# Accumulator evacuation moved to ScalarE with per-bank hand-back to TensorE, and the between-layer work respread over four bodies

A Trainium2 kernel in raw Bass, reviewed for correctness before it was run.

## The reference

~~~python
import numpy as np
import jax
import jax.numpy as jnp
def _softmax(x, axis=-1):
    return jax.nn.softmax(x, axis=axis)
def _gelu(x):
    return jax.nn.gelu(x, approximate=True)
def _silu(x):
    return jax.nn.silu(x)
def _sigmoid(x):
    return jax.nn.sigmoid(x)
def _layernorm(x, axis=-1, eps=1e-05):
    m = jnp.mean(x, axis=axis, keepdims=True)
    v = jnp.var(x, axis=axis, keepdims=True)
    return (x - m) / jnp.sqrt(v + eps)
def _scatter_add(tgt, idx, src, axis=0):
    return tgt.at[idx].add(src)
def _segment_sum(src, seg, n):
    return jax.ops.segment_sum(src, seg, n)
kernel_name = 'mk_adj_preln_d2_adj_r2_6bac71'
def setup_inputs(seed: int=0):
    np.random.seed(seed)
    _w = jnp.asarray
    def _rec_inputs():
        import jax
        import jax.numpy as jnp
        _gk = jax.random.key(seed)
        x = -0.000929 + 1 * jax.random.normal(jax.random.fold_in(_gk, 1), (8192, 128), jnp.float32)
        _a = jax.random.bernoulli(jax.random.fold_in(_gk, 2), 0.000976562, (8192, 8192))
        adj = _a.astype(jnp.int32)
        return (x, adj)
    x, adj = _rec_inputs()
    def _L0_gnn_setup():
        import jax, jax.numpy as jnp
        import numpy as np
        N = 4096
        IN_F = 128
        OUT_F = 128
        ALPHA = 0.2
        NEG_INF = -9000000000000000.0
        key = jax.random.key(seed)
        k1, k2, k3, k4 = jax.random.split(key, 4)
        h = jax.random.normal(k1, (N, IN_F), dtype=jnp.float32)
        adj = jax.random.randint(k2, (N, N), 0, 2, dtype=jnp.int32)
        W = jax.random.normal(k3, (IN_F, OUT_F), dtype=jnp.float32) * (1.0 / np.sqrt(IN_F))
        limit = 1.414 * np.sqrt(6.0 / (2 * OUT_F + 1))
        a = jax.random.uniform(k4, (2 * OUT_F, 1), dtype=jnp.float32, minval=-limit, maxval=limit)
        return {'h': h, 'adj': adj, 'W': W, 'a': a}
    _L0_gnn_all = _L0_gnn_setup()
    _L0_gnn_in = {k: v for k, v in _L0_gnn_all.items() if k in ('W', 'a')}
    del _L0_gnn_all
    def _L1_gnn_setup():
        import jax, jax.numpy as jnp
        import numpy as np
        ALPHA = 0.2
        NEG_INF = -9000000000000000.0
        key = jax.random.key(seed)
        k1, k2, k3, k4 = jax.random.split(key, 4)
        N, F_IN, F_OUT = (4096, 128, 128)
        h = jax.random.normal(k1, (N, F_IN), dtype=jnp.float32)
        adj = jax.random.randint(k2, (N, N), 0, 2, dtype=jnp.int32)
        W = jax.random.normal(k3, (F_IN, F_OUT), dtype=jnp.float32) * (1.414 / np.sqrt(F_IN))
        a = jax.random.normal(k4, (2 * F_OUT, 1), dtype=jnp.float32) * (1.414 / np.sqrt(2 * F_OUT))
        return {'h': h, 'adj': adj, 'W': W, 'a': a}
    _L1_gnn_all = _L1_gnn_setup()
    _L1_gnn_in = {k: v for k, v in _L1_gnn_all.items() if k in ('W', 'a')}
    del _L1_gnn_all
    return {'x': x, 'adj': adj, 'L0_gnn_W': _L0_gnn_in['W'], 'L0_gnn_a': _L0_gnn_in['a'], 'L1_gnn_W': _L1_gnn_in['W'], 'L1_gnn_a': _L1_gnn_in['a']}
def reference(x, adj, L0_gnn_W, L0_gnn_a, L1_gnn_W, L1_gnn_a):
    import jax
    import jax.numpy as jnp
    def _L0_gnn_ref(h, adj, W, a):
        import jax, jax.numpy as jnp
        import numpy as np
        N = 4096
        IN_F = 128
        OUT_F = 128
        ALPHA = 0.2
        NEG_INF = -9000000000000000.0
        Wh = h @ W
        a1 = a[:OUT_F, 0]
        a2 = a[OUT_F:, 0]
        s1 = Wh @ a1
        s2 = Wh @ a2
        e = jax.nn.leaky_relu(s1[:, None] + s2[None, :], negative_slope=ALPHA)
        masked = jnp.where(adj > 0, e, NEG_INF)
        attention = jax.nn.softmax(masked, axis=1)
        h_prime = attention @ Wh
        return jax.nn.elu(h_prime)
    def _L1_gnn_ref(h, adj, W, a):
        import jax, jax.numpy as jnp
        import numpy as np
        ALPHA = 0.2
        NEG_INF = -9000000000000000.0
        Wh = h @ W
        F_out = W.shape[1]
        e_src = Wh @ a[:F_out, 0]
        e_dst = Wh @ a[F_out:, 0]
        e = jax.nn.leaky_relu(e_src[:, None] + e_dst[None, :], negative_slope=ALPHA)
        attention = jax.nn.softmax(jnp.where(adj > 0, e, NEG_INF), axis=1)
        h_prime = attention @ Wh
        return h_prime
    h = jnp.maximum(_layernorm(x, axis=-1), 0.0)
    x = x + _L0_gnn_ref(h, adj, L0_gnn_W, L0_gnn_a)
    h = jnp.maximum(_layernorm(x, axis=-1), 0.0)
    x = x + _L1_gnn_ref(h, adj, L1_gnn_W, L1_gnn_a)
    return x
_drawn_inputs = setup_inputs
def setup_inputs(seed=0):
    import zlib
    import numpy as np
    out = dict(_drawn_inputs(seed))
    spreads = {}
    factors = {}
    for name, (base, spread) in spreads.items():
        noise = np.random.default_rng([zlib.crc32(name.encode()), seed]).standard_normal(out[name].shape)
        drawn = base * np.exp(spread * noise) if base else spread * noise
        out[name] = jnp.asarray(drawn.astype(out[name].dtype))
    for name, factor in factors.items():
        out[name] = (out[name] * factor).astype(out[name].dtype)
    return out
~~~

## The kernel before

This version passed the check below.

~~~python
from contextlib import ExitStack
import concourse.bass as bass
from concourse import mybir
ALU = mybir.AluOpType
ACT = mybir.ActivationFunctionType
AX_X = mybir.AxisListType.X
F32 = mybir.dt.float32
BF16 = mybir.dt.bfloat16
I8 = mybir.dt.int8
I32 = mybir.dt.int32
P = 128
SLOPE = 0.2
EPS = 1e-5
def gat_two_layers(nc, x, adj, w0, a0, w1, a1, out):
    N, F = x.shape
    NT = N // P
    BT = 8
    BI = BT * P
    NB = NT // BT
    CT = 4
    CJ = CT * P
    BODY = 2 * CT
    NCC = NT // BODY
    EARLY = 3
    GW = F + 1
    PW = F + 2
    PER_BANK = 3
    BANKS = 3
    SLOTS = BANKS * PER_BANK
    PAIRS = BODY // 2
    AHEAD = 2
    PR = 4
    HR = BT // 2
    UNITS = NT // HR
    ONE = -64
    TINY = 2.0 ** -100
    ctx = ExitStack()
    with ctx:
        def sb(name, shape, dt=F32):
            return ctx.enter_context(nc.sbuf_tensor(name, shape, dt))
        def sem(name):
            return ctx.enter_context(nc.semaphore(name))
        g_sb = [sb(f"g{l}_sb", [P, NT, PW]) for l in range(2)]
        q_sb = sb("q_sb", [P, N])
        x_all = q_sb[:, :].rearrange("p (t f) -> p t f", f=F)
        adj_sb = sb("adj_sb", [P, 4, HR, CJ], I32)
        row_sb = sb("row_sb", [P, 2, BT, CJ // 2], BF16)
        col_sb = sb("col_sb", [P, 2, CT // 2, BI], BF16)
        p_sb = sb("p_sb", [P, PR, BI])
        hp = sb("hp", [P, SLOTS, F])
        xb = sb("xb", [P, BT, F])
        xn = sb("xn", [P, BT, F])
        ex = sb("ex", [P, BT, F])
        rl = sb("rl", [P, BT, F])
        hid = sb("hid", [P, 2, HR, F])
        hT = sb("hT", [P, 2, HR * P])
        rec = sb("rec", [P, SLOTS])
        bn = sb("bn", [P, 2 * BT, 6])
        mv = sb("mv", [P, 2 * BT, 2])
        ve = sb("ve", [P, 2 * BT])
        rstd = sb("rstd", [P, 2 * BT])
        eps_t = sb("eps_t", [P, BT])
        mhalf = sb("mhalf", [P, BT])
        t_sb = sb("t_sb", [P, NT])
        f_sb = sb("f_sb", [P, NT])
        qc_sb = sb("qc_sb", [P, NT])
        qT_sb = sb("qT_sb", [NT, P])
        wa = sb("wa", [P, 2, PW])
        w_T = sb("w_T", [P, P])
        a_sb = sb("a_sb", [P, 2, 2])
        ident = sb("ident", [P, P])
        ident16 = sb("ident16", [P, P], BF16)
        ones = sb("ones", [P, P])
        tiny16 = sb("tiny16", [P, P], BF16)
        hsum = sb("hsum", [P, UNITS])
        hs = sb("hs", [P, 1])
        hs_rep = sb("hs_rep", [P, P])
        mean_v = sb("mean_v", [P, GW])
        m_hi = sb("m_hi", [P, GW], BF16)
        m_mid = sb("m_mid", [P, GW], BF16)
        rest1 = sb("rest1", [P, GW])
        rest2 = sb("rest2", [P, GW])
        mean16 = sb("mean16", [P, PER_BANK, GW], BF16)
        mx = sb("mx", [P, 4])
        psum = ctx.enter_context(nc.psum_tensor("psum", [P, 8, 512], F32))
        bank = [psum[:, i, :] for i in range(8)]
        pt = [bank[3].bitcast(BF16), bank[4].bitcast(BF16)]
        PROJECTION_BANKS = [(5, 6, 7), (2, 3, 4)]
        SETS = [2, 1]
        mask_dram = nc.dram_tensor("mask_cols", [NB, NCC * 2, P, CT // 2 * BI], BF16, kind="Internal").ap()
        x1_dram = nc.dram_tensor("x1_rows", [NB, P, BT, F], F32, kind="Internal").ap()
        q_dram = [nc.dram_tensor(f"q_row{l}", [NT, P], F32, kind="Internal").ap() for l in range(2)]
        def acc_tile(r):
            return bank[r // PER_BANK][:, (r % PER_BANK) * GW:(r % PER_BANK) * GW + GW]
        L = range(2)
        x_first, x_rest, w_in = sem("x_first"), sem("x_rest"), sem("w_in")
        const_ready, half_ready, col_zeroed = sem("const_ready"), sem("half_ready"), sem("col_zeroed")
        wprep_pe, wprep_sb = sem("wprep_pe"), sem("wprep_sb")
        adj_in = [sem(f"adj_in{i}") for i in range(4)]
        converted = sem("converted")
        transposed = sem("transposed")
        evacuated = sem("evacuated")
        stored = [sem(f"stored{i}") for i in range(2)]
        mask_in = [sem(f"mask_in{i}") for i in range(2)]
        p_ready = [sem(f"p_ready{l}") for l in L]
        p_used = [sem(f"p_used{l}") for l in L]
        rec_done = [sem(f"rec_done{l}") for l in L]
        acc_saved = [sem(f"acc_saved{l}") for l in L]
        xb_in = [sem(f"xb_in{l}") for l in L]
        elu_s, elu_v, xn_ready = sem("elu_s"), sem("elu_v"), [sem(f"xn_ready{l}") for l in L]
        xn_out = [sem(f"xn_out{l}") for l in L]
        xn_free = [sem(f"xn_free{l}") for l in L]
        stats_v = [sem(f"stats_v{l}") for l in L]
        parts_seen = sem("parts_seen")
        stats_done = [sem(f"stats_done{l}") for l in L]
        eps_added = [sem(f"eps_added{l}") for l in L]
        rstd_ready = [sem(f"rstd_ready{l}") for l in L]
        hid_ready = [sem(f"hid_ready{l}") for l in L]
        ht_pe = [sem(f"ht_pe{l}") for l in L]
        ht_ready = [sem(f"ht_ready{l}") for l in L]
        wh_ready = [sem(f"wh_ready{l}") for l in L]
        wh_copied = [sem(f"wh_copied{l}") for l in L]
        mx_v, mx_pe = [sem(f"mx_v{l}") for l in L], [sem(f"mx_pe{l}") for l in L]
        hs_v = [sem(f"hs_v{l}") for l in L]
        exps = [sem(f"exps{l}") for l in L]
        q_v = [sem(f"q_v{l}") for l in L]
        q_pe = [sem(f"q_pe{l}") for l in L]
        q_out, q_first, q_rest = ([sem(f"{n}{l}") for l in L] for n in ("q_out", "q_first", "q_rest"))
        f_placed = [sem(f"f_placed{l}") for l in L]
        g_ready = [sem(f"g_ready{l}") for l in L]
        mean_s = [sem(f"mean_s{l}") for l in L]
        ADJ_SLOTS, ROW_SLOT_PAIRS, PT_SLOTS, COL_SLOTS, HID_SLOTS = 4, CT // 2, 2, BODY, 2
        x_v = x.rearrange("(b m p s) f -> b p m (s f)", p=P, s=2, m=BT // 2)
        xt_v = x.rearrange("(m p s) f -> p m (s f)", p=P, s=2)
        out_v = out.rearrange("(b m p s) f -> b p m (s f)", p=P, s=2, m=BT // 2)
        adj_v = adj.rearrange("(b h m p s) (c j) -> b h m p s c j", p=P, s=2, m=HR // 2, h=2, c=NCC * 2)
        def in_pairs(rows):
            return rows.rearrange("p (m s) f -> p m (s f)", s=2)
        block = ctx.enter_context(nc.Block())
        @block.sync
        def _(sp):
            FIRST = 2 * BT
            sp.dma_start(in_pairs(x_all[:, 0:FIRST, :]), xt_v[:, 0:FIRST // 2, :]).then_inc(x_first, 16)
            for l, (w, a) in enumerate(((w0, a0), (w1, a1))):
                sp.dma_start(wa[:, l, 0:F], w).then_inc(w_in, 16)
                with nc.allow_non_contiguous_dma(reason="256 score weights, once"):
                    sp.dma_start(a_sb[:, l, :], a.rearrange("(k f) o -> f (k o)", k=2)).then_inc(w_in, 16)
            sp.dma_start(in_pairs(x_all[:, FIRST:NT, :]), xt_v[:, FIRST // 2:NT // 2, :]).then_inc(x_rest, 16)
            with sp.Fori(0, NB) as ib:
                with sp.Fori(0, NCC) as cc:
                    body = ib * NCC + cc
                    for slot in range(ADJ_SLOTS):
                        ch, half = slot // 2, slot % 2
                        sp.wait_ge(converted, body * 4 + slot + 1)
                        for m in range(HR // 2):
                            src = adj_v[bass.ds(ib, 1), half, m, :, :, bass.ds(cc * 2 + ch, 1), :]
                            sp.dma_start(adj_sb[:, slot, 2 * m:2 * m + 2, :], src.rearrange("a p s c j -> p (a s) (c j)")).then_inc(adj_in[slot], 16)
            for slot in range(2):
                sp.wait_ge(converted, NB * NCC * 4 + slot + 1)
                for m in range(HR // 2):
                    sp.dma_start(adj_sb[:, slot, 2 * m:2 * m + 2, :], adj_v[0, slot, m, :, :, 0, :]).then_inc(adj_in[slot], 16)
            for ch in range(2):
                sp.wait_ge(stored[ch], 16 * (NB * NCC + 1))
            sp.wait_ge(p_ready[0], NB * NT + COL_SLOTS)
            sp.wait_ge(evacuated, NB * NT // 2 + AHEAD + PT_SLOTS)
            with sp.Fori(0, NB) as ib:
                with sp.Fori(0, NCC) as cc:
                    body = ib * NCC + cc
                    for ch in range(2):
                        sp.wait_ge(p_ready[1], body * BODY + ch * CT + CT)
                        src = mask_dram[bass.ds(ib, 1), bass.ds(cc * 2 + ch, 1), :, :]
                        sp.dma_start(col_sb[:, ch, :, :], src.rearrange("a c p (d i) -> p (a c d) i", d=CT // 2)).then_inc(mask_in[ch], 16)
        @block.gpsimd
        def _(pool):
            nc.gpsimd.memset(eps_t[:, :], EPS).then_inc(half_ready, 1)
            nc.gpsimd.memset(mhalf[:, :], -0.5).then_inc(half_ready, 1)
            nc.gpsimd.memset(ident[:, :], 0.0).then_inc(const_ready, 1)
            nc.gpsimd.memset(ones[:, :], 1.0).then_inc(const_ready, 1)
            nc.gpsimd.memset(tiny16[:, :], ONE * TINY).then_inc(const_ready, 1)
            pool.wait_ge(half_ready, 2)
            pool.wait_ge(const_ready, 3)
            nc.gpsimd.affine_select(out=ident[:, :], in_=ident[:, :], compare_op=ALU.not_equal, fill=1.0, base=0,
                                    pattern=[[-1, P]], channel_multiplier=1).then_inc(const_ready, 1)
            pool.wait_ge(const_ready, 4)
            nc.gpsimd.tensor_copy(ident16[:, :], ident[:, :]).then_inc(const_ready, 1)
            pool.sem_inc(xn_free[0], 1)
            def inverse_deviation(l, side, count):
                s = slice(side * BT, side * BT + BT)
                pool.wait_ge(stats_done[l], count)
                nc.gpsimd.tensor_tensor(ve[:, s], mv[:, s, 1:2].rearrange("p t o -> p (t o)"), eps_t[:, :], ALU.add).then_inc(eps_added[l], 1)
                pool.wait_ge(eps_added[l], count)
                nc.gpsimd.tensor_tensor(rstd[:, s], ve[:, s], mhalf[:, :], ALU.pow).then_inc(rstd_ready[l], 1)
            def spread_q(l):
                pool.wait_ge(q_v[l], 2)
                pool.dma_start(q_dram[l], qT_sb[:, :]).then_inc(q_out[l], 16)
                pool.wait_ge(q_out[l], 16)
                row = q_dram[l].rearrange("t p -> (t p)")
                pool.dma_start(q_sb[:, 0:BI], row[0:BI].partition_broadcast(P)).then_inc(q_first[l], 16)
                if NB > 1:
                    pool.dma_start(q_sb[:, BI:N], row[BI:N].partition_broadcast(P)).then_inc(q_rest[l], 16)
            with pool.Fori(0, NB // 2) as pair:
                for side in range(2):
                    inverse_deviation(0, side, pair * 2 + side + 1)
            spread_q(0)
            with pool.Fori(0, NB) as e:
                pool.dma_start(in_pairs(xb[:, :, :]), x_v[bass.ds(e, 1)].rearrange("a p m f -> p (a m) f")).then_inc(xb_in[0], 16)
                inverse_deviation(1, 0, e + 1)
                pool.dma_start(x1_dram[bass.ds(e, 1)].rearrange("a p t f -> p (a t) f"), xn[:, :, :]).then_inc(xn_out[0], 16)
                pool.wait_ge(xn_out[0], e * 16 + 16)
                pool.sem_inc(xn_free[0], 1)
            spread_q(1)
        @block.scalar
        def _(act):
            act.sem_inc(evacuated, PT_SLOTS)
            for l in L:
                act.sem_inc(ht_ready[l], SETS[l])
                act.sem_inc(wh_copied[l], SETS[l])
            for l in L:
                act.wait_ge(wprep_pe, 2 * l + 1)
                nc.scalar.activation(w_T[:, :], bank[0][:, 0:P], ACT.Copy).then_inc(wprep_sb, 1)
                act.wait_ge(wprep_pe, 2 * l + 2)
                nc.scalar.activation(wa[:, l, F:PW], bank[1][:, 0:2], ACT.Copy).then_inc(wprep_sb, 1)
            def relu_half(l, unit, half, banks):
                act.wait_ge(ht_pe[l], unit + 1 + HID_SLOTS)
                act.wait_ge(wh_ready[l], unit + 1)
                nc.scalar.activation(hT[:, half, :], bank[banks[0]], ACT.Relu,
                                     accum_out=hsum[:, bass.ds(unit, 1)]).then_inc(ht_ready[l], 1)
            def copy_projection(l, unit, banks):
                act.wait_ge(wh_ready[l], unit + 1 + 2)
                g = g_sb[l]
                nc.scalar.activation(g[:, bass.ds(unit * HR, 3), :], bank[banks[1]][:, 0:3 * PW].rearrange("p (t w) -> p t w", w=PW), ACT.Copy)
                nc.scalar.activation(g[:, bass.ds(unit * HR + 3, 1), :], bank[banks[2]][:, 0:PW].rearrange("p (t w) -> p t w", w=PW),
                                     ACT.Copy).then_inc(wh_copied[l], 1)
            def exponentials(l):
                s1 = g_sb[l][:, :, F:F + 1].rearrange("p t o -> p (t o)")
                s2 = g_sb[l][:, :, F + 1:PW].rearrange("p t o -> p (t o)")
                act.wait_ge(mx_v[l], 4)
                nc.scalar.activation(qc_sb[:, :], s1, ACT.Exp, bias=mx[:, 2:3], scale=-(1 - SLOPE)).then_inc(exps[l], 1)
                nc.scalar.activation(f_sb[:, :], s2, ACT.Exp, bias=mx[:, 3:4], scale=SLOPE).then_inc(exps[l], 1)
                nc.scalar.activation(t_sb[:, :], s2, ACT.Exp, bias=mx[:, 2:3], scale=1 - SLOPE).then_inc(exps[l], 1)
            with act.Fori(0, NB // 2) as pair:
                for k in range(4):
                    relu_half(0, pair * 4 + k, k % 2, PROJECTION_BANKS[k % 2])
                    if k:
                        copy_projection(0, pair * 4 + k - 1, PROJECTION_BANKS[(k - 1) % 2])
                copy_projection(0, pair * 4 + 3, PROJECTION_BANKS[1])
            exponentials(0)
            act.wait_ge(col_zeroed, 1)
            for ch in range(2):
                act.dma_start(mask_dram[NB - 1, 2 * NCC - 2 + ch], col_sb[:, ch, :, :].rearrange("p d i -> p (d i)")).then_inc(stored[ch], 16)
            def evacuate(q, pair):
                act.wait_ge(transposed, pair + 1 + ROW_SLOT_PAIRS)
                act.wait_ge(p_ready[0], pair * 2 + 2)
                nc.scalar.activation(col_sb[:, q // 2, q % 2, :], pt[q % 2], ACT.Copy).then_inc(evacuated, 1)
            def store(ch, ib, cc, pairs_done):
                act.wait_ge(evacuated, pairs_done + PT_SLOTS)
                dst = mask_dram[bass.ds(ib, 1), bass.ds(cc * 2 + ch, 1), :, :].rearrange("a c p w -> p (a c w)")
                act.dma_start(dst, col_sb[:, ch, :, :].rearrange("p d i -> p (d i)")).then_inc(stored[ch], 16)
            def elu_parts(e, part):
                act.wait_ge(acc_saved[0], e + 1)
                o, fn = ((ex, ACT.Exp), (rl, ACT.Relu))[part]
                nc.scalar.activation(o[:, :, :], hp[:, 0:BT, :], fn).then_inc(elu_s, 1)
            def masks_out(ib, cc, early=None):
                body = ib * NCC + cc
                for k in range(BODY):
                    if k % CT == 0:
                        act.wait_ge(stored[k // CT], body * 16 + 16)
                    if k % 2 == 0:
                        evacuate(k // 2, body * PAIRS + k // 2)
                    if k == CT:
                        store(0, ib, cc, body * PAIRS + PAIRS // 2)
                    if early is not None:
                        at, e = early * BODY + k, ib - 1
                        if at == 4 or at == 5:
                            elu_parts(e, at - 4)
                        if at == 16 or at == 20:
                            relu_half(1, e * 2 + (at - 16) // 4, (at - 16) // 4, PROJECTION_BANKS[0])
                        if at == 19 or at == 23:
                            copy_projection(1, e * 2 + (at - 19) // 4, PROJECTION_BANKS[0])
                store(1, ib, cc, body * PAIRS + PAIRS)
            with act.Fori(0, NCC) as cc:
                masks_out(0, cc)
            with act.Fori(1, NB) as ib:
                for j in range(EARLY):
                    masks_out(ib, j, early=j)
                with act.Fori(EARLY, NCC) as cc:
                    masks_out(ib, cc)
            act.wait_ge(stored[0], 16 * (NB * NCC + 1))
            for q in range(AHEAD):
                evacuate(q, NB * NCC * PAIRS + q)
            e = NB - 1
            for part in range(2):
                elu_parts(e, part)
            for half in range(2):
                relu_half(1, e * 2 + half, half, PROJECTION_BANKS[0])
                copy_projection(1, e * 2 + half, PROJECTION_BANKS[0])
            exponentials(1)
            act.wait_ge(xn_out[0], 16 * NB)
            act.sem_inc(xn_free[1], 1)
            act.dma_start(xb[:, :, :], x1_dram[0]).then_inc(xb_in[1], 16)
            with act.Fori(0, NB - 1) as e:
                act.wait_ge(xn_ready[1], e + 1)
                act.dma_start(out_v[bass.ds(e, 1)].rearrange("a p m f -> p (a m) f"), in_pairs(xn[:, :, :])).then_inc(xn_out[1], 16)
                act.dma_start(xb[:, :, :], x1_dram[bass.ds(e + 1, 1)].rearrange("a p t f -> p (a t) f")).then_inc(xb_in[1], 16)
                act.wait_ge(xn_out[1], e * 16 + 16)
                act.sem_inc(xn_free[1], 1)
            act.wait_ge(xn_ready[1], NB)
            act.dma_start(out_v[NB - 1], in_pairs(xn[:, :, :])).then_inc(xn_out[1], 16)
            act.wait_ge(xn_out[1], 16 * NB)
        @block.vector
        def _(dve):
            nc.vector.memset(col_sb[:, :, :, :].bitcast(F32), 0.0).then_inc(col_zeroed, 1)
            dve.sem_inc(converted, ADJ_SLOTS)
            for l in L:
                dve.sem_inc(p_ready[l], COL_SLOTS)
            def statistics(l, src, side, count):
                for t in range(BT):
                    ins = nc.vector.bn_stats(bn[:, side * BT + t, :], src(t))
                ins.then_inc(stats_v[l], 1)
                dve.wait_ge(stats_v[l], count)
                dve.sem_inc(parts_seen, 1)
                for t in range(BT):
                    ins = nc.vector.bn_aggr(mv[:, side * BT + t, :], bn[:, side * BT + t, :])
                ins.then_inc(stats_done[l], 1)
            def normalise(l, src, side, half, unit):
                dve.wait_ge(ht_pe[l], unit + 1)
                for t in range(HR):
                    i = side * BT + half * HR + t
                    ins = nc.vector.tensor_scalar(hid[:, half, t, :], src(half * HR + t), mv[:, i, 0:1], rstd[:, i:i + 1],
                                                  ALU.subtract, ALU.mult)
                ins.then_inc(hid_ready[l], 1)
            def convert(slot, value, chunk_free=None):
                dve.wait_ge(adj_in[slot], value)
                if chunk_free is not None:
                    dve.wait_ge(transposed, chunk_free)
                half = slot % 2
                nc.vector.tensor_scalar(row_sb[:, slot // 2, half * HR:(half + 1) * HR, :].bitcast(I8), adj_sb[:, slot, :, :], 0, ONE,
                                        ALU.is_gt, ALU.mult).then_inc(converted, 1)
            def scale_operands(l):
                g = g_sb[l]
                s2 = g[:, :, F + 1:PW].rearrange("p t o -> p (t o)")
                dve.wait_ge(wh_copied[l], UNITS + SETS[l])
                nc.vector.tensor_reduce(mx[:, 0:1], s2, AX_X, ALU.max).then_inc(mx_v[l], 1)
                nc.vector.tensor_reduce(hs[:, :], hsum[:, :], AX_X, ALU.add).then_inc(hs_v[l], 1)
                dve.wait_ge(mx_pe[l], 1)
                nc.vector.tensor_reduce(mx[0:1, 1:2], bank[7][0:1, 0:P], AX_X, ALU.max).then_inc(mx_v[l], 1)
                dve.wait_ge(mx_pe[l], 2)
                nc.vector.tensor_scalar(mx[:, 2:3], bank[6][:, 0:1], -(1 - SLOPE), None, ALU.mult).then_inc(mx_v[l], 1)
                nc.vector.tensor_scalar(mx[:, 3:4], bank[6][:, 0:1], -SLOPE, None, ALU.mult).then_inc(mx_v[l], 1)
                dve.wait_ge(hs_v[l], 1)
                nc.vector.tensor_scalar(hs_rep[:, :], ones[:, :], hs[:, 0:1], 1.0 / N, ALU.mult, ALU.mult).then_inc(hs_v[l], 1)
                dve.wait_ge(exps[l], 1)
                nc.vector.tensor_scalar(qc_sb[:, :], qc_sb[:, :], 1.0, None, ALU.min).then_inc(q_v[l], 1)
                dve.wait_ge(q_pe[l], 1)
                nc.vector.tensor_copy(qT_sb[:, :], bank[7][0:NT, P:2 * P]).then_inc(q_v[l], 1)
                if l == 0:
                    convert(0, 32)
                    convert(1, 32)
                dve.wait_ge(mx_pe[l], 3)
                nc.vector.tensor_copy(mean_v[:, 0:F], bank[5][:, 0:F]).then_inc(mean_s[l], 1)
                nc.vector.memset(mean_v[:, F:GW], 1.0).then_inc(mean_s[l], 1)
                dve.wait_ge(mean_s[l], 2)
                nc.vector.tensor_copy(m_hi[:, :], mean_v[:, :]).then_inc(mean_s[l], 1)
                dve.wait_ge(mean_s[l], 3)
                nc.vector.tensor_tensor(rest1[:, :], mean_v[:, :], m_hi[:, :], ALU.subtract).then_inc(mean_s[l], 1)
                dve.wait_ge(mean_s[l], 4)
                nc.vector.tensor_copy(m_mid[:, :], rest1[:, :]).then_inc(mean_s[l], 1)
                dve.wait_ge(mean_s[l], 5)
                nc.vector.tensor_tensor(rest2[:, :], rest1[:, :], m_mid[:, :], ALU.subtract).then_inc(mean_s[l], 1)
                dve.wait_ge(mean_s[l], 6)
                nc.vector.tensor_scalar(rest2[:, :], rest2[:, :], ident[:, 2:3], None, ALU.mult).then_inc(mean_s[l], 1)
                dve.wait_ge(mean_s[l], 7)
                nc.vector.scalar_tensor_tensor(out=rest1[:, :], in0=m_mid[:, :], scalar=ident[:, 1:2], in1=rest2[:, :],
                                               op0=ALU.mult, op1=ALU.add).then_inc(mean_s[l], 1)
                dve.wait_ge(mean_s[l], 8)
                for k in range(PER_BANK):
                    ins = nc.vector.scalar_tensor_tensor(out=mean16[:, k, :], in0=m_hi[:, :], scalar=ident[:, 0:1], in1=rest1[:, :],
                                                         op0=ALU.mult, op1=ALU.add)
                ins.then_inc(mean_s[l], 1)
                dve.wait_ge(exps[l], 3)
                nc.vector.tensor_copy(g[:, :, F:GW].rearrange("p t o -> p (t o)"), f_sb[:, :]).then_inc(f_placed[l], 1)
                scale_g(l, 0)
            def scale_g(l, part):
                tiles = bass.ds(part * BODY, BODY)
                g = g_sb[l][:, tiles, 0:F]
                nc.vector.tensor_tensor(g, g, f_sb[:, tiles].to_broadcast([P, BODY, F]), ALU.mult).then_inc(g_ready[l], 1)
            def make_p(l, k, ib, cc, step):
                mask = col_sb[:, k // CT, k % CT // 2, :].bitcast(I8).rearrange("p (i s) -> p i s", s=2)[:, :, k % 2]
                dve.wait_ge(p_used[l], step + 1)
                nc.vector.scalar_tensor_tensor(out=p_sb[:, k % PR, :], in0=q_sb[:, bass.ds(ib * BI, BI)],
                                               scalar=t_sb[:, bass.ds(cc * BODY + k, 1)], in1=mask,
                                               op0=ALU.max, op1=ALU.mult).then_inc(p_ready[l], 1)
            def save_block(l, e):
                dve.wait_ge(p_used[l], e * NT + NT + PR)
                acc = psum[:, 0:BANKS, 0:PER_BANK * GW].rearrange("p k (t w) -> p k t w", w=GW)
                nc.vector.reciprocal(rec[:, :].rearrange("p (k t) -> p k t", k=BANKS),
                                     acc[:, :, :, F:GW].rearrange("p k t o -> p k (t o)")).then_inc(rec_done[l], 1)
                dve.wait_ge(rec_done[l], e + 1)
                nc.vector.tensor_tensor(hp[:, :, :].rearrange("p (k t) f -> p k t f", k=BANKS), acc[:, :, :, 0:F],
                                        rec[:, :].rearrange("p (k t) -> p k t", k=BANKS).to_broadcast([P, BANKS, PER_BANK, F]),
                                        ALU.mult).then_inc(acc_saved[l], 1)
            def elu_sum(e):
                dve.wait_ge(elu_s, e * 2 + 2)
                nc.vector.scalar_tensor_tensor(out=ex[:, :, :], in0=ex[:, :, :], scalar=1.0, in1=rl[:, :, :],
                                               op0=ALU.min, op1=ALU.add).then_inc(elu_v, 1)
            def residual(e):
                dve.wait_ge(elu_v, e + 1)
                dve.wait_ge(xb_in[0], e * 16 + 16)
                dve.wait_ge(xn_free[0], e + 1)
                nc.vector.scalar_tensor_tensor(out=xn[:, :, :], in0=ex[:, :, :], scalar=-1.0, in1=xb[:, :, :],
                                               op0=ALU.add, op1=ALU.add).then_inc(xn_ready[0], 1)
            def new_statistics(e):
                dve.wait_ge(xn_ready[0], e + 1)
                statistics(1, lambda t: xn[:, t, :], 0, e + 1)
            def new_normalise(e, half):
                if half == 0:
                    dve.wait_ge(rstd_ready[1], e + 1)
                normalise(1, lambda t: xn[:, t, :], 0, half, e * 2 + half)
            def result(e):
                dve.wait_ge(acc_saved[1], e + 1)
                dve.wait_ge(xb_in[1], e * 16 + 16)
                dve.wait_ge(xn_free[1], e + 1)
                nc.vector.tensor_tensor(xn[:, :, :], hp[:, 0:BT, :], xb[:, :, :], ALU.add).then_inc(xn_ready[1], 1)
            dve.wait_ge(x_first, 16)
            with dve.Fori(0, NB // 2) as pair:
                def rows(side):
                    return lambda t: x_all[:, bass.ds(pair * 2 * BT + side * BT + t, 1), :].rearrange("p t f -> p (t f)")
                for side in range(2):
                    statistics(0, rows(side), side, pair * 2 + side + 1)
                for side in range(2):
                    dve.wait_ge(rstd_ready[0], pair * 2 + side + 1)
                    for half in range(2):
                        normalise(0, rows(side), side, half, pair * 4 + side * 2 + half)
                dve.wait_ge(x_rest, 16)
            scale_operands(0)
            def layer0_body(ib, cc, early=None, scale=None):
                body = ib * NCC + cc
                for k in range(BODY):
                    if k % 2 == 0:
                        dve.wait_ge(evacuated, body * PAIRS + k // 2 + 1 + PT_SLOTS)
                    make_p(0, k, ib, cc, body * BODY + k)
                    if k < 2:
                        convert(2 + k, body * 32 + 32, body * PAIRS + ROW_SLOT_PAIRS)
                    if k in (CT, CT + 1):
                        convert(k - CT, body * 32 + 64, body * PAIRS + PAIRS // 2 + ROW_SLOT_PAIRS)
                    if k == 2 and scale is not None:
                        scale_g(0, scale)
                    if early is not None:
                        at, e = early * BODY + k, ib - 1
                        if at == 2:
                            save_block(0, e)
                        if at == 6:
                            elu_sum(e)
                        if at == 7:
                            residual(e)
                        if at == 9:
                            new_statistics(e)
                        if at == 13 or at == 14:
                            new_normalise(e, at - 13)
            dve.wait_ge(q_first[0], 16)
            with dve.Fori(0, NCC - 1) as cc:
                layer0_body(0, cc, scale=cc + 1)
            layer0_body(0, NCC - 1)
            if NB > 1:
                dve.wait_ge(q_rest[0], 16)
            with dve.Fori(1, NB) as ib:
                for j in range(EARLY):
                    layer0_body(ib, j, early=j)
                with dve.Fori(EARLY, NCC) as cc:
                    layer0_body(ib, cc)
            e = NB - 1
            save_block(0, e)
            elu_sum(e)
            residual(e)
            new_statistics(e)
            for half in range(2):
                new_normalise(e, half)
            scale_operands(1)
            def layer1_body(ib, cc, early=False, scale=None):
                body = ib * NCC + cc
                for k in range(BODY):
                    if k % CT == 0:
                        dve.wait_ge(mask_in[k // CT], body * 16 + 16)
                    make_p(1, k, ib, cc, body * BODY + k)
                    if k == 2 and scale is not None:
                        scale_g(1, scale)
                    if early and k == 2:
                        save_block(1, ib - 1)
                    if early and k == 5:
                        result(ib - 1)
            dve.wait_ge(q_first[1], 16)
            with dve.Fori(0, NCC - 1) as cc:
                layer1_body(0, cc, scale=cc + 1)
            layer1_body(0, NCC - 1)
            if NB > 1:
                dve.wait_ge(q_rest[1], 16)
            with dve.Fori(1, NB) as ib:
                layer1_body(ib, 0, early=True)
                with dve.Fori(1, NCC) as cc:
                    layer1_body(ib, cc)
            save_block(1, NB - 1)
            result(NB - 1)
        @block.tensor
        def _(pe):
            pe.sem_inc(transposed, ROW_SLOT_PAIRS)
            for l in L:
                pe.sem_inc(p_used[l], PR)
                pe.sem_inc(ht_pe[l], HID_SLOTS)
                pe.sem_inc(wh_ready[l], 2)
            pe.wait_ge(w_in, 64)
            pe.wait_ge(const_ready, 5)
            for l in L:
                if l:
                    pe.wait_ge(wprep_sb, 2)
                pe.transpose(bank[0][:, 0:P], wa[:, l, 0:F], ident[:, :]).then_inc(wprep_pe, 1)
                pe.wait_ge(wprep_sb, 2 * l + 1)
                pe.matmul(bank[1][:, 0:2], w_T[:, :], a_sb[:, l, :], start=True, stop=True).then_inc(wprep_pe, 1)
            pe.wait_ge(wprep_sb, 4)
            def transpose_half(l, unit, half, banks):
                pe.wait_ge(hid_ready[l], unit + 1)
                pe.wait_ge(ht_ready[l], unit + 1)
                for t in range(HR):
                    mm = pe.transpose(bank[banks[0]][:, t * P:(t + 1) * P], hid[:, half, t, :], ident[:, :])
                mm.then_inc(ht_pe[l], 1)
            def project_half(l, unit, half, banks):
                pe.wait_ge(ht_ready[l], unit + 1 + SETS[l])
                pe.wait_ge(wh_copied[l], unit + 1)
                for t in range(HR):
                    o = bank[banks[1 + t // 3]][:, (t % 3) * PW:(t % 3) * PW + PW]
                    mm = pe.matmul(o, hT[:, half, t * P:(t + 1) * P], wa[:, l, :], start=(t % 3 == 0), stop=True, skip_group_check=True)
                mm.then_inc(wh_ready[l], 1)
            def share(l):
                pe.wait_ge(mx_v[l], 1)
                pe.transpose(bank[7][0:1, 0:P], mx[:, 0:1], ident[:, :]).then_inc(mx_pe[l], 1)
                pe.wait_ge(mx_v[l], 2)
                pe.matmul(bank[6][:, 0:1], ones[0:1, :], mx[0:1, 1:2], start=True, stop=True).then_inc(mx_pe[l], 1)
                pe.wait_ge(hs_v[l], 2)
                pe.matmul(bank[5][:, 0:F], hs_rep[:, :], wa[:, l, 0:F], start=True, stop=True).then_inc(mx_pe[l], 1)
                pe.wait_ge(q_v[l], 1)
                pe.transpose(bank[7][0:NT, P:2 * P], qc_sb[:, :], ident[:, :]).then_inc(q_pe[l], 1)
            def transposes(q, pieces, pair_ahead):
                if q % 2 == 0:
                    pe.wait_ge(converted, pieces + ADJ_SLOTS)
                pe.wait_ge(evacuated, pair_ahead + 1)
                for r in range(BT):
                    mm = pe.transpose(pt[q % 2][:, r * P:(r + 1) * P],
                                      row_sb[:, q // 2, r, (q % 2) * P:(q % 2 + 1) * P], ident16[:, :])
                mm.then_inc(transposed, 1)
            def open_accumulators(l, ib):
                for k in range(BANKS):
                    pe.matmul(bank[k][:, 0:PER_BANK * GW], tiny16[:, :], mean16[:, :, :].rearrange("p t w -> p (t w)"),
                              start=True, stop=False, skip_group_check=True)
            def products(l, k, cc, step):
                pe.wait_ge(p_ready[l], step + 1 + COL_SLOTS)
                g = g_sb[l][:, bass.ds(cc * BODY + k, 1), 0:GW].rearrange("p t w -> p (t w)")
                for r in range(BT):
                    mm = pe.matmul(acc_tile(r), p_sb[:, k % PR, r * P:(r + 1) * P], g, start=False, stop=False,
                                   skip_group_check=True)
                mm.then_inc(p_used[l], 1)
            with pe.Fori(0, NB // 2) as pair:
                for k in range(4):
                    transpose_half(0, pair * 4 + k, k % 2, PROJECTION_BANKS[k % 2])
                    if k:
                        project_half(0, pair * 4 + k - 1, (k - 1) % 2, PROJECTION_BANKS[(k - 1) % 2])
                project_half(0, pair * 4 + 3, 1, PROJECTION_BANKS[1])
            share(0)
            for q in range(AHEAD):
                transposes(q, 2, q)
            def layer0_body(ib, cc, early=None, scaled=False):
                body = ib * NCC + cc
                if scaled:
                    pe.wait_ge(g_ready[0], cc + 1)
                for k in range(BODY):
                    if k % 2:
                        q = k // 2 + AHEAD
                        transposes(q % PAIRS, 2 * (2 * body + q // 2) + 2, body * PAIRS + q)
                    products(0, k, cc, body * BODY + k)
                    if early is not None:
                        at, e = early * BODY + k, ib - 1
                        if at == 15 or at == 18:
                            project_half(1, e * 2 + (at - 15) // 3, (at - 15) // 3, PROJECTION_BANKS[0])
                        if at == 12 or at == 15:
                            transpose_half(1, e * 2 + (at - 12) // 3, (at - 12) // 3, PROJECTION_BANKS[0])
            pe.wait_ge(mean_s[0], 9)
            pe.wait_ge(f_placed[0], 1)
            open_accumulators(0, 0)
            with pe.Fori(0, NCC) as cc:
                layer0_body(0, cc, scaled=True)
            with pe.Fori(1, NB) as ib:
                pe.wait_ge(acc_saved[0], ib)
                open_accumulators(0, ib)
                for j in range(EARLY):
                    layer0_body(ib, j, early=j)
                with pe.Fori(EARLY, NCC) as cc:
                    layer0_body(ib, cc)
            e = NB - 1
            for half in range(2):
                transpose_half(1, e * 2 + half, half, PROJECTION_BANKS[0])
                project_half(1, e * 2 + half, half, PROJECTION_BANKS[0])
            share(1)
            def layer1_body(ib, cc, scaled=False):
                body = ib * NCC + cc
                if scaled:
                    pe.wait_ge(g_ready[1], cc + 1)
                for k in range(BODY):
                    products(1, k, cc, body * BODY + k)
            pe.wait_ge(mean_s[1], 9)
            pe.wait_ge(f_placed[1], 1)
            open_accumulators(1, 0)
            with pe.Fori(0, NCC) as cc:
                layer1_body(0, cc, scaled=True)
            with pe.Fori(1, NB) as ib:
                pe.wait_ge(acc_saved[1], ib)
                open_accumulators(1, ib)
                with pe.Fori(0, NCC) as cc:
                    layer1_body(ib, cc)
_INS = ['x', 'adj', 'L0_gnn_W', 'L0_gnn_a', 'L1_gnn_W', 'L1_gnn_a']
_OUTS = [((8192, 128), 'float32')]
def kernel(**inputs):
    import numpy as _np
    import concourse.bacc as _bacc
    from concourse import mybir as _mybir
    from concourse.bass_utils import run_bass_kernel_spmd as _run
    nc = _bacc.Bacc("TRN2", target_bir_lowering=False, num_devices=1)
    arrays, args = {}, []
    for name in _INS:
        a = _np.ascontiguousarray(inputs[name])
        arrays[f"in_{name}_dram"] = a
        args.append(nc.dram_tensor(f"in_{name}_dram", a.shape, _mybir.dt.from_np(a.dtype), kind="ExternalInput").ap())
    for i, (shape, dtype) in enumerate(_OUTS):
        dt = _mybir.dt.from_np(_np.dtype(dtype))
        args.append(nc.dram_tensor(f"out_{i}_dram", shape, dt, kind="ExternalOutput").ap())
    gat_two_layers(nc, *args)
    r = _run(nc, [arrays], core_ids=[0])
    got = tuple(r.results[0][f"out_{i}_dram"] for i in range(len(_OUTS)))
    return got[0]
~~~

## The change

At a row-block boundary, TensorE previously waited until VectorE had normalised all three accumulator banks straight out of PSUM. Now ScalarE copies each bank into a widened `hp`, denominator column included, as soon as that bank's last product is done. TensorE reopens the banks one at a time behind those copies, and VectorE takes the reciprocal and multiplies in SBUF. The layer-1 statistics, normalise, transpose and projection steps are spread over four bodies instead of three, so each engine's extra work falls in thinner slices.

~~~diff
--- before.py
+++ after.py
@@ -20,9 +20,9 @@
     CT = 4
     CJ = CT * P
     BODY = 2 * CT
     NCC = NT // BODY
-    EARLY = 3
+    EARLY = 4
     GW = F + 1
     PW = F + 2
     PER_BANK = 3
     BANKS = 3
@@ -46,9 +46,9 @@
         adj_sb = sb("adj_sb", [P, 4, HR, CJ], I32)
         row_sb = sb("row_sb", [P, 2, BT, CJ // 2], BF16)
         col_sb = sb("col_sb", [P, 2, CT // 2, BI], BF16)
         p_sb = sb("p_sb", [P, PR, BI])
-        hp = sb("hp", [P, SLOTS, F])
+        hp = sb("hp", [P, SLOTS, GW])
         xb = sb("xb", [P, BT, F])
         xn = sb("xn", [P, BT, F])
         ex = sb("ex", [P, BT, F])
         rl = sb("rl", [P, BT, F])
@@ -104,8 +104,10 @@
         mask_in = [sem(f"mask_in{i}") for i in range(2)]
         p_ready = [sem(f"p_ready{l}") for l in L]
         p_used = [sem(f"p_used{l}") for l in L]
         rec_done = [sem(f"rec_done{l}") for l in L]
+        bank_done = [[sem(f"bank{k}_done{l}") for k in range(BANKS - 1)] for l in L]
+        acc_copied = [sem(f"acc_copied{l}") for l in L]
         acc_saved = [sem(f"acc_saved{l}") for l in L]
         xb_in = [sem(f"xb_in{l}") for l in L]
         elu_s, elu_v, xn_ready = sem("elu_s"), sem("elu_v"), [sem(f"xn_ready{l}") for l in L]
         xn_out = [sem(f"xn_out{l}") for l in L]
@@ -255,12 +257,20 @@
             def store(ch, ib, cc, pairs_done):
                 act.wait_ge(evacuated, pairs_done + PT_SLOTS)
                 dst = mask_dram[bass.ds(ib, 1), bass.ds(cc * 2 + ch, 1), :, :].rearrange("a c p w -> p (a c w)")
                 act.dma_start(dst, col_sb[:, ch, :, :].rearrange("p d i -> p (d i)")).then_inc(stored[ch], 16)
+            def copy_accumulators(l, e):
+                for k in range(BANKS):
+                    if k < BANKS - 1:
+                        act.wait_ge(bank_done[l][k], e * NT + NT)
+                    else:
+                        act.wait_ge(p_used[l], e * NT + NT + PR)
+                    nc.scalar.activation(hp[:, k * PER_BANK:(k + 1) * PER_BANK, :].rearrange("p t w -> p (t w)"),
+                                         bank[k][:, 0:PER_BANK * GW], ACT.Copy).then_inc(acc_copied[l], 1)
             def elu_parts(e, part):
                 act.wait_ge(acc_saved[0], e + 1)
                 o, fn = ((ex, ACT.Exp), (rl, ACT.Relu))[part]
-                nc.scalar.activation(o[:, :, :], hp[:, 0:BT, :], fn).then_inc(elu_s, 1)
+                nc.scalar.activation(o[:, :, :], hp[:, 0:BT, 0:F], fn).then_inc(elu_s, 1)
             def masks_out(ib, cc, early=None):
                 body = ib * NCC + cc
                 for k in range(BODY):
                     if k % CT == 0:
@@ -270,14 +280,16 @@
                     if k == CT:
                         store(0, ib, cc, body * PAIRS + PAIRS // 2)
                     if early is not None:
                         at, e = early * BODY + k, ib - 1
-                        if at == 4 or at == 5:
-                            elu_parts(e, at - 4)
-                        if at == 16 or at == 20:
-                            relu_half(1, e * 2 + (at - 16) // 4, (at - 16) // 4, PROJECTION_BANKS[0])
-                        if at == 19 or at == 23:
-                            copy_projection(1, e * 2 + (at - 19) // 4, PROJECTION_BANKS[0])
+                        if at == 3:
+                            copy_accumulators(0, e)
+                        if at == 6 or at == 7:
+                            elu_parts(e, at - 6)
+                        if at == 24 or at == 28:
+                            copy_projection(1, e * 2 + (at - 24) // 4, PROJECTION_BANKS[0])
+                        if at == 20 or at == 24:
+                            relu_half(1, e * 2 + (at - 20) // 4, (at - 20) // 4, PROJECTION_BANKS[0])
                 store(1, ib, cc, body * PAIRS + PAIRS)
             with act.Fori(0, NCC) as cc:
                 masks_out(0, cc)
             with act.Fori(1, NB) as ib:
@@ -288,8 +300,9 @@
             act.wait_ge(stored[0], 16 * (NB * NCC + 1))
             for q in range(AHEAD):
                 evacuate(q, NB * NCC * PAIRS + q)
             e = NB - 1
+            copy_accumulators(0, e)
             for part in range(2):
                 elu_parts(e, part)
             for half in range(2):
                 relu_half(1, e * 2 + half, half, PROJECTION_BANKS[0])
@@ -298,13 +311,15 @@
             act.wait_ge(xn_out[0], 16 * NB)
             act.sem_inc(xn_free[1], 1)
             act.dma_start(xb[:, :, :], x1_dram[0]).then_inc(xb_in[1], 16)
             with act.Fori(0, NB - 1) as e:
+                copy_accumulators(1, e)
                 act.wait_ge(xn_ready[1], e + 1)
                 act.dma_start(out_v[bass.ds(e, 1)].rearrange("a p m f -> p (a m) f"), in_pairs(xn[:, :, :])).then_inc(xn_out[1], 16)
                 act.dma_start(xb[:, :, :], x1_dram[bass.ds(e + 1, 1)].rearrange("a p t f -> p (a t) f")).then_inc(xb_in[1], 16)
                 act.wait_ge(xn_out[1], e * 16 + 16)
                 act.sem_inc(xn_free[1], 1)
+            copy_accumulators(1, NB - 1)
             act.wait_ge(xn_ready[1], NB)
             act.dma_start(out_v[NB - 1], in_pairs(xn[:, :, :])).then_inc(xn_out[1], 16)
             act.wait_ge(xn_out[1], 16 * NB)
         @block.vector
@@ -312,12 +327,14 @@
             nc.vector.memset(col_sb[:, :, :, :].bitcast(F32), 0.0).then_inc(col_zeroed, 1)
             dve.sem_inc(converted, ADJ_SLOTS)
             for l in L:
                 dve.sem_inc(p_ready[l], COL_SLOTS)
-            def statistics(l, src, side, count):
-                for t in range(BT):
+            def partial_statistics(l, src, side, tiles):
+                for t in tiles:
                     ins = nc.vector.bn_stats(bn[:, side * BT + t, :], src(t))
-                ins.then_inc(stats_v[l], 1)
+                if t == BT - 1:
+                    ins.then_inc(stats_v[l], 1)
+            def statistics(l, side, count):
                 dve.wait_ge(stats_v[l], count)
                 dve.sem_inc(parts_seen, 1)
                 for t in range(BT):
                     ins = nc.vector.bn_aggr(mv[:, side * BT + t, :], bn[:, side * BT + t, :])
@@ -390,15 +407,12 @@
                 nc.vector.scalar_tensor_tensor(out=p_sb[:, k % PR, :], in0=q_sb[:, bass.ds(ib * BI, BI)],
                                                scalar=t_sb[:, bass.ds(cc * BODY + k, 1)], in1=mask,
                                                op0=ALU.max, op1=ALU.mult).then_inc(p_ready[l], 1)
             def save_block(l, e):
-                dve.wait_ge(p_used[l], e * NT + NT + PR)
-                acc = psum[:, 0:BANKS, 0:PER_BANK * GW].rearrange("p k (t w) -> p k t w", w=GW)
-                nc.vector.reciprocal(rec[:, :].rearrange("p (k t) -> p k t", k=BANKS),
-                                     acc[:, :, :, F:GW].rearrange("p k t o -> p k (t o)")).then_inc(rec_done[l], 1)
+                dve.wait_ge(acc_copied[l], e * BANKS + BANKS)
+                nc.vector.reciprocal(rec[:, :], hp[:, :, F:GW].rearrange("p t o -> p (t o)")).then_inc(rec_done[l], 1)
                 dve.wait_ge(rec_done[l], e + 1)
-                nc.vector.tensor_tensor(hp[:, :, :].rearrange("p (k t) f -> p k t f", k=BANKS), acc[:, :, :, 0:F],
-                                        rec[:, :].rearrange("p (k t) -> p k t", k=BANKS).to_broadcast([P, BANKS, PER_BANK, F]),
+                nc.vector.tensor_tensor(hp[:, :, 0:F], hp[:, :, 0:F], rec[:, :].to_broadcast([P, SLOTS, F]),
                                         ALU.mult).then_inc(acc_saved[l], 1)
             def elu_sum(e):
                 dve.wait_ge(elu_s, e * 2 + 2)
                 nc.vector.scalar_tensor_tensor(out=ex[:, :, :], in0=ex[:, :, :], scalar=1.0, in1=rl[:, :, :],
@@ -408,26 +422,28 @@
                 dve.wait_ge(xb_in[0], e * 16 + 16)
                 dve.wait_ge(xn_free[0], e + 1)
                 nc.vector.scalar_tensor_tensor(out=xn[:, :, :], in0=ex[:, :, :], scalar=-1.0, in1=xb[:, :, :],
                                                op0=ALU.add, op1=ALU.add).then_inc(xn_ready[0], 1)
-            def new_statistics(e):
-                dve.wait_ge(xn_ready[0], e + 1)
-                statistics(1, lambda t: xn[:, t, :], 0, e + 1)
+            def new_partial_statistics(e, tiles):
+                if 0 in tiles:
+                    dve.wait_ge(xn_ready[0], e + 1)
+                partial_statistics(1, lambda t: xn[:, t, :], 0, tiles)
             def new_normalise(e, half):
                 if half == 0:
                     dve.wait_ge(rstd_ready[1], e + 1)
                 normalise(1, lambda t: xn[:, t, :], 0, half, e * 2 + half)
             def result(e):
                 dve.wait_ge(acc_saved[1], e + 1)
                 dve.wait_ge(xb_in[1], e * 16 + 16)
                 dve.wait_ge(xn_free[1], e + 1)
-                nc.vector.tensor_tensor(xn[:, :, :], hp[:, 0:BT, :], xb[:, :, :], ALU.add).then_inc(xn_ready[1], 1)
+                nc.vector.tensor_tensor(xn[:, :, :], hp[:, 0:BT, 0:F], xb[:, :, :], ALU.add).then_inc(xn_ready[1], 1)
             dve.wait_ge(x_first, 16)
             with dve.Fori(0, NB // 2) as pair:
                 def rows(side):
                     return lambda t: x_all[:, bass.ds(pair * 2 * BT + side * BT + t, 1), :].rearrange("p t f -> p (t f)")
                 for side in range(2):
-                    statistics(0, rows(side), side, pair * 2 + side + 1)
+                    partial_statistics(0, rows(side), side, range(BT))
+                    statistics(0, side, pair * 2 + side + 1)
                 for side in range(2):
                     dve.wait_ge(rstd_ready[0], pair * 2 + side + 1)
                     for half in range(2):
                         normalise(0, rows(side), side, half, pair * 4 + side * 2 + half)
@@ -446,18 +462,20 @@
                     if k == 2 and scale is not None:
                         scale_g(0, scale)
                     if early is not None:
                         at, e = early * BODY + k, ib - 1
-                        if at == 2:
+                        if at == 4:
                             save_block(0, e)
-                        if at == 6:
+                        if at == 8:
                             elu_sum(e)
-                        if at == 7:
+                        if at == 9:
                             residual(e)
-                        if at == 9:
-                            new_statistics(e)
-                        if at == 13 or at == 14:
-                            new_normalise(e, at - 13)
+                        if 10 <= at < 14:
+                            new_partial_statistics(e, range(2 * (at - 10), 2 * (at - 10) + 2))
+                        if at == 14:
+                            statistics(1, 0, e + 1)
+                        if at == 16 or at == 17:
+                            new_normalise(e, at - 16)
             dve.wait_ge(q_first[0], 16)
             with dve.Fori(0, NCC - 1) as cc:
                 layer0_body(0, cc, scale=cc + 1)
             layer0_body(0, NCC - 1)
@@ -471,9 +489,10 @@
             e = NB - 1
             save_block(0, e)
             elu_sum(e)
             residual(e)
-            new_statistics(e)
+            new_partial_statistics(e, range(BT))
+            statistics(1, 0, NB)
             for half in range(2):
                 new_normalise(e, half)
             scale_operands(1)
             def layer1_body(ib, cc, early=False, scale=None):
@@ -483,11 +502,11 @@
                         dve.wait_ge(mask_in[k // CT], body * 16 + 16)
                     make_p(1, k, ib, cc, body * BODY + k)
                     if k == 2 and scale is not None:
                         scale_g(1, scale)
-                    if early and k == 2:
+                    if early and k == 4:
                         save_block(1, ib - 1)
-                    if early and k == 5:
+                    if early and k == 6:
                         result(ib - 1)
             dve.wait_ge(q_first[1], 16)
             with dve.Fori(0, NCC - 1) as cc:
                 layer1_body(0, cc, scale=cc + 1)
@@ -545,18 +564,22 @@
                 for r in range(BT):
                     mm = pe.transpose(pt[q % 2][:, r * P:(r + 1) * P],
                                       row_sb[:, q // 2, r, (q % 2) * P:(q % 2 + 1) * P], ident16[:, :])
                 mm.then_inc(transposed, 1)
-            def open_accumulators(l, ib):
-                for k in range(BANKS):
-                    pe.matmul(bank[k][:, 0:PER_BANK * GW], tiny16[:, :], mean16[:, :, :].rearrange("p t w -> p (t w)"),
-                              start=True, stop=False, skip_group_check=True)
-            def products(l, k, cc, step):
+            def open_accumulators(k):
+                pe.matmul(bank[k][:, 0:PER_BANK * GW], tiny16[:, :], mean16[:, :, :].rearrange("p t w -> p (t w)"),
+                          start=True, stop=False, skip_group_check=True)
+            def products(l, k, cc, step, new_block=None):
                 pe.wait_ge(p_ready[l], step + 1 + COL_SLOTS)
                 g = g_sb[l][:, bass.ds(cc * BODY + k, 1), 0:GW].rearrange("p t w -> p (t w)")
                 for r in range(BT):
+                    if new_block is not None and r % PER_BANK == 0:
+                        pe.wait_ge(acc_copied[l], new_block * BANKS - BANKS + r // PER_BANK + 1)
+                        open_accumulators(r // PER_BANK)
                     mm = pe.matmul(acc_tile(r), p_sb[:, k % PR, r * P:(r + 1) * P], g, start=False, stop=False,
                                    skip_group_check=True)
+                    if r % PER_BANK == PER_BANK - 1:
+                        mm.then_inc(bank_done[l][r // PER_BANK], 1)
                 mm.then_inc(p_used[l], 1)
             with pe.Fori(0, NB // 2) as pair:
                 for k in range(4):
                     transpose_half(0, pair * 4 + k, k % 2, PROJECTION_BANKS[k % 2])
@@ -573,23 +596,22 @@
                 for k in range(BODY):
                     if k % 2:
                         q = k // 2 + AHEAD
                         transposes(q % PAIRS, 2 * (2 * body + q // 2) + 2, body * PAIRS + q)
-                    products(0, k, cc, body * BODY + k)
+                    products(0, k, cc, body * BODY + k, new_block=ib if early == 0 and k == 0 else None)
                     if early is not None:
                         at, e = early * BODY + k, ib - 1
-                        if at == 15 or at == 18:
-                            project_half(1, e * 2 + (at - 15) // 3, (at - 15) // 3, PROJECTION_BANKS[0])
-                        if at == 12 or at == 15:
-                            transpose_half(1, e * 2 + (at - 12) // 3, (at - 12) // 3, PROJECTION_BANKS[0])
+                        if at == 16 or at == 19:
+                            transpose_half(1, e * 2 + (at - 16) // 3, (at - 16) // 3, PROJECTION_BANKS[0])
+                        if at == 20 or at == 25:
+                            project_half(1, e * 2 + (at - 20) // 5, (at - 20) // 5, PROJECTION_BANKS[0])
             pe.wait_ge(mean_s[0], 9)
             pe.wait_ge(f_placed[0], 1)
-            open_accumulators(0, 0)
+            for k in range(BANKS):
+                open_accumulators(k)
             with pe.Fori(0, NCC) as cc:
                 layer0_body(0, cc, scaled=True)
             with pe.Fori(1, NB) as ib:
-                pe.wait_ge(acc_saved[0], ib)
-                open_accumulators(0, ib)
                 for j in range(EARLY):
                     layer0_body(ib, j, early=j)
                 with pe.Fori(EARLY, NCC) as cc:
                     layer0_body(ib, cc)
@@ -597,23 +619,23 @@
             for half in range(2):
                 transpose_half(1, e * 2 + half, half, PROJECTION_BANKS[0])
                 project_half(1, e * 2 + half, half, PROJECTION_BANKS[0])
             share(1)
-            def layer1_body(ib, cc, scaled=False):
+            def layer1_body(ib, cc, first=False, scaled=False):
                 body = ib * NCC + cc
                 if scaled:
                     pe.wait_ge(g_ready[1], cc + 1)
                 for k in range(BODY):
-                    products(1, k, cc, body * BODY + k)
+                    products(1, k, cc, body * BODY + k, new_block=ib if first and k == 0 else None)
             pe.wait_ge(mean_s[1], 9)
             pe.wait_ge(f_placed[1], 1)
-            open_accumulators(1, 0)
+            for k in range(BANKS):
+                open_accumulators(k)
             with pe.Fori(0, NCC) as cc:
                 layer1_body(0, cc, scaled=True)
             with pe.Fori(1, NB) as ib:
-                pe.wait_ge(acc_saved[1], ib)
-                open_accumulators(1, ib)
-                with pe.Fori(0, NCC) as cc:
+                layer1_body(ib, 0, first=True)
+                with pe.Fori(1, NCC) as cc:
                     layer1_body(ib, cc)
 _INS = ['x', 'adj', 'L0_gnn_W', 'L0_gnn_a', 'L1_gnn_W', 'L1_gnn_a']
 _OUTS = [((8192, 128), 'float32')]
 def kernel(**inputs):
~~~

## The check

The check is the build for the chip, then a run in the instruction-level simulator with its race detector on. The run must end, and the outputs must be finite and agree with the reference within bounds. The ways it can end:

A. it passes
B. a data race: two accesses to the same memory (SBUF, PSUM or DRAM) that nothing orders, a PSUM bank conflict among them
C. a semaphore race: a wait that different increments can meet, or an increment or clear that is not ordered with a wait and can change what the wait sees
D. deadlock or hang: instructions wait on each other for ever, whether the build finds the cycle, the simulator stops, or the run times out
E. NaN or inf turns up in an output or on the way
F. wrong values: finite, but they differ from the reference by more than the check allows
G. a read of memory that was never written or still holds another tile's data, or an access out of bounds
H. the build refuses the kernel: no space, an operand or instruction that the hardware rules do not allow, or a check of the builder such as low-precision accumulation
I. the chip stops the program with an error

## The review, before the run

Constants: NT=64, NB=8, BODY=8, NCC=8, PAIRS=4, PER_BANK=BANKS=3, PR=4, GW=129.

**Accumulator banks 0-2.** TensorE writes and ScalarE reads. `mm.then_inc(bank_done[l][r // PER_BANK], 1)` fires at r=2 and r=5 only, since r stops at 7. So `bank_done` rises once per step from 0 and equals `e*NT+NT` exactly after block e. Bank 2 uses `p_used >= e*NT+NT+PR`, which includes the initial PR.
- Reopening waits `acc_copied >= 3*ib-3+r//3+1`, that is 3e+1, 3e+2, 3e+3, matching the three copy increments in bank order.
- No bank is reopened before its copy, and copies overlap only writes to other banks.
- VectorE no longer touches these banks.
- Block 0 of layer 1 opens without `acc_copied`. It waits `mean_s[1] >= 9`, which follows `save_block(0, 7)` and hence `acc_copied[0] >= 24`.

**PSUM contents.** Slot 8 gets no products, but the opening matmul covers all 387 columns. Its denominator is -64·2^-100, a normal number, so the reciprocal is finite as before.

**`hp`.** ScalarE writes, VectorE scales in place, then ScalarE (layer 0) or VectorE (layer 1) reads.
- Write to scale: `dve.wait_ge(acc_copied[l], e * BANKS + BANKS)`.
- Scale to ELU: `acc_saved[0] >= e+1`. That same wait orders the next block's copy after VectorE.
- Layer 1: `result(e)` reads `hp`. ScalarE waits `xn_ready[1] >= e+1` before looping to `copy_accumulators(1, e + 1)`, and the last copy follows the loop's final such wait.
- `rec`: read-after-write is held by `rec_done`. Reuse is ordered through `acc_saved` or `xn_ready`, then `acc_copied`.

**Deadlock at the layer-0 boundary.** This deserves the least trust.
- ScalarE reaches the copy at k=3 after evacuating pairs 0 and 1. Their transposes ran at k=5 and k=7 of the previous body, and the `p_ready` counts needed are previous-body tiles.
- TensorE's k=0 needs `make_p(0)`, which needs pair 0 only.
- VectorE's `make_p(4)` needs pair 2, transposed at TensorE's k=1 and evacuated at ScalarE's k=4, after the copy. `save_block` follows it.
- ScalarE's ELU at 6 needs that save. Before it, `evacuate(3)` needs TensorE's k=3 only. No cycle.

**Deadlock in the respread projection.**
- TensorE: transpose unit 0 at 16, unit 1 at 19; project at 20 and 25. ScalarE: relu at 20 and 24; copy at 24 and 28.
- TensorE 19 waits for ScalarE 20, which needs only the pair transposed at TensorE 17 and transpose unit 0 at 16.
- ScalarE 24 copies unit 0 (projected at 20), then does relu 1 (transposed at 19). Its evacuation needs TensorE 21.
- TensorE 25 waits for both ScalarE 24 actions. ScalarE 28 needs TensorE 25.
- VectorE normalises at 16 and 17 after statistics at 14, leaving GpSimd to produce `rstd`.
- All positions are below 32 and every engine uses EARLY=4.
- Bank 5 and banks 6-7 reuse is still held by `ht_ready` and `wh_copied`.

**Deadlock in layer 1.** ScalarE's `copy_accumulators(1, e)` comes after `xn_ready[1] >= e`, which VectorE supplies at k=6 of block e's first body. TensorE then finishes block e without ScalarE. At the end, `acc_copied` reaches 24.

**Split statistics.** Tiles 0-1, 2-3, 4-5, 6-7 run at positions 10-13. Only t=7 increments `stats_v`, so the count stays one per block. The increment sits on the last `bn_stats` in engine order, as in the old code. `xn` is held by `xn_free[0]`. The tail calls `statistics(1, 0, NB)`, equal to e+1.

**Shapes and space.** `hp` grows by 36 bytes per partition; the total is about 198 KiB against roughly 208 usable. The copy is 387 contiguous elements on both sides, inside one bank. `rec.to_broadcast([P, SLOTS, F])` has the same form as `f_sb` in `scale_g`. There are about 86 semaphores. No GpSimd instruction or DMA touches PSUM, and both VectorE inputs start at partition 0.

**Numerics.** The fp32 Copy precedes the same reciprocal and multiply. Rows without neighbours keep their 2^-94 scale in normal range.

A 0.91, B 0.03, C 0.01, D 0.02, E 0.005, F 0.01, G 0.005, H 0.01, I 0.00
Forecast: A

## The result

The version passed the check.

## Why

The run shows that the changed kernel builds, ends, trips no race report and agrees with the reference. The explanation below comes from the code. None of the slips described were run.

**Banks 0 to 2.** TensorE writes each bank and ScalarE reads it.
- `mm.then_inc(bank_done[l][r // PER_BANK], 1)` fires at r=2 and r=5, the last product of banks 0 and 1 in each step. These semaphores start at 0, so `e * NT + NT` is met only after step 64 of the block.
- Bank 2 waits on `p_used`, which starts at PR=4, so its value is `e * NT + NT + PR`. Without the PR, that wait would already be met after step 60 of 64. Only the bank 1 wait before it would then hold ScalarE, which could read bank 2 while the last two products of step 64 write it. With PR added to the `bank_done` value, ScalarE would wait for steps of the next block while TensorE's first step waits for `acc_copied`.

**Reopening.** For block ib, TensorE waits for `acc_copied` at 3·ib−2, 3·ib−1 and 3·ib. Those are the three copies of block ib−1, in bank order. The start flag clears accumulate state only in its own 2 KiB bank, as the Trainium skill's page "PSUM — Partial Sum Buffer" states, so reopening bank 0 does not disturb the banks still being copied. The test `r % PER_BANK == 0` puts each opening before that bank's first product. An opening after a product would discard it.

**Order at the layer-0 boundary.** The copy stands at `at == 3` on ScalarE.
- Before it in that body come the `stored[0]` wait, on stores of earlier bodies, and `evacuate(0)` and `evacuate(1)`, whose `p_ready` counts ask for tiles of the previous body. TensorE transposed their pairs at k=5 and k=7 of the previous body.
- TensorE's k=0 products wait for the copies. The transpose of pair 2 comes later, at k=1.
- VectorE's `make_p` for k=4 waits for `p_used` from this block's k=0 products and for pair 2. Both lie behind the copy, and `save_block` follows.
- Position 3 is the last one that works. At `at == 4`, ScalarE's `evacuate(2)` would precede the copy and wait for TensorE's k=1, while TensorE would stand at k=0 waiting for `acc_copied`. That is a deadlock.

**The `hp` buffer.** It is now written by ScalarE, scaled in place by VectorE, then read.
- `dve.wait_ge(acc_copied[l], e * BANKS + BANKS)` covers all three copies.
- In layer 0, `act.wait_ge(acc_saved[0], e + 1)` holds the ELU reads. It also holds the next block's copy, which comes later in ScalarE's program.
- In layer 1, VectorE reads `hp` in `result`. ScalarE's `act.wait_ge(xn_ready[1], e + 1)` stands between two copies. The next copy's own `bank_done` wait orders it too, since the last step of that block needs a tile that VectorE makes after `result`.

**Respread layer-1 work.**
- TensorE's transposes at positions 16 and 19 and projections at 20 and 25 interleave with ScalarE's relu at 20 and 24 and copies at 24 and 28.
- TensorE 19 needs the relu at ScalarE 20, whose own evacuation needs TensorE no further than 17.
- TensorE 25 needs ScalarE 24, whose evacuation needs TensorE no further than 21.
- All positions lie below 4·8=32.

**Numbers.** Slot 8 gets no product, but the opening matmul covers 387 columns, so its denominator is −2^−94 and its reciprocal is finite. `stats_v` still rises once per block, because only t=7 carries the increment.

No timing is shown, so the evidence does not settle whether the change is faster.

## On a chip

The Trainium skill's page "PSUM — Partial Sum Buffer" states that the chip does not arbitrate between two engines on one bank and quadrant; it raises an error and may return wrong data. The code's semaphores keep ScalarE's copy and TensorE's reopening of each bank apart, but nothing shown is a chip run of this version. Its speed there is not run either.

## The review in hindsight

The forecast was right. The deciding step was the walk through the layer-0 boundary: ScalarE reaches the copy having needed no work later than the previous body, so TensorE's new wait inside the first step closes no cycle. The count of `bank_done` from 0 against `p_used` with its initial PR settled the other main risk.

One step was thinner than it looked. For `make_p(4)` the review named pair 2 as the need. It left out the direct wait `dve.wait_ge(p_used[l], step + 1)`, which with PR=4 asks for this block's k=0 products and so for all three copies. The conclusion stands, because pair 2's transpose comes after those products in TensorE's program.

The review also did not say how close the placement is: the copy at position 3 works and position 4 would not, since `evacuate(2)` comes first there. Giving that margin would have shown why this place deserved the least trust.

## What to carry to other kernels

When a drain moves to another engine, list what that engine must finish before the drain, and check that none of it needs the work that the drain releases. Then move the drain one position later on paper, to see how much margin there is. When a new semaphore stands beside an old one for the same event, compare their starting values before comparing the waits. When accumulator banks are handed back one at a time, check that each copy waits for its bank's last product, and that each bank's opening waits for that bank's own copy and precedes its first product.
